# A change to a kernel

A Trainium2 kernel in raw Bass. Each change is traced through the code before it is run; then its result is given, and at the end why.

## The inputs

The reference program's inputs, by name, type and shape:

~~~text
x: float32 [6250, 128]
src: int32 [100000]
dst: int32 [100000]
edge_attr_32: float32 [100000, 32]
L0_gnn_l0_W0: float32 [128, 128]
L0_gnn_l0_b0: float32 [128]
L0_gnn_l0_W1: float32 [128, 128]
L0_gnn_l0_b1: float32 [128]
L0_gnn_l0_mbn_g: float32 [128]
L0_gnn_l0_mbn_b: float32 [128]
L0_gnn_l0_bn_g: float32 [128]
L0_gnn_l0_bn_b: float32 [128]
L0_gnn_l1_W0: float32 [128, 128]
L0_gnn_l1_b0: float32 [128]
L0_gnn_l1_W1: float32 [128, 128]
L0_gnn_l1_b1: float32 [128]
L0_gnn_l1_mbn_g: float32 [128]
L0_gnn_l1_mbn_b: float32 [128]
L0_gnn_l1_bn_g: float32 [128]
L0_gnn_l1_bn_b: float32 [128]
L1_gnn_W_self: float32 [4, 128, 128]
L1_gnn_W_neigh: float32 [4, 128, 128]
L1_gnn_bias: float32 [4, 128]
L2_gnn_W_message: float32 [128, 160]
L2_gnn_W_node: float32 [128, 128]
L2_gnn_W1: float32 [128, 256]
L2_gnn_b1: float32 [128]
L2_gnn_ln1_g: float32 [128]
L2_gnn_ln1_b: float32 [128]
L2_gnn_W2: float32 [128, 128]
L2_gnn_b2: float32 [128]
L2_gnn_ln2_g: float32 [128]
L2_gnn_ln2_b: float32 [128]
L2_gnn_ln_g: float32 [128]
L2_gnn_ln_b: float32 [128]
L3_gnn_W1: float32 [128, 128]
L3_gnn_b1: float32 [128]
L3_gnn_W2: float32 [128, 128]
L3_gnn_b2: float32 [128]
~~~

## The kernel

This version passes the check below. Parts that the changes do not touch are left out, as marked.

~~~python
# ... lines 1 to 3 stand in the diff
F32 = mybir.dt.float32
F16 = mybir.dt.float16
BF16 = mybir.dt.bfloat16
F8 = mybir.dt.float8e4
I32 = mybir.dt.int32
ALU = mybir.AluOpType
ACT = mybir.ActivationFunctionType
AX = mybir.AxisListType.X
AXY = mybir.AxisListType.XY
P = 128
D = 128
N = 6250
E = 100000
DE = 32
EPS = 1e-5
SRC_W = 128
NS = -(-N // SRC_W)
US = 7
NP = NS * SRC_W
STRIP = US * SRC_W
NU = NP // STRIP
HALF = STRIP // 2
assert NP == NU * STRIP
PAIR = 2 * P
NT = -(-NP // PAIR)
NL = 2 * NT
SU = STRIP // 2
TU = NT * P
# ... lines 32 to 36 left out
COLS = 784
# ... lines 38 to 42 left out
WD = 4
# ... lines 44 to 49 left out
NHALF = 2 * NU
NQUAD = NBATCH * NBW // 4
NSUP = 196
PIECE = NSUP // (2 * NHALF)
# ... lines 54 to 59 stand in the diff
GH = GT // GU
GCAP = GT * P
NGH = GU * US
LN_SCALE = 12
CH = HALF
NCH = NP // CH
LASTCH = N - (NCH - 1) * CH
class Sem:
    def __init__(self, handle):
        self.h = handle
        self.base = 0
    def at(self, value):
        return self.base + value
# ... lines 73 to 80 left out
class Core:
    def __init__(self, nc, ctx):
        self.nc = nc
        self.ctx = ctx
        self.sems = {}
        self.spare = []
        self.path = ""
        self.n = 0
    def sem(self, name, fresh=False):
        if name not in self.sems and self.spare and not fresh:
            self.sems[name] = self.spare.pop()
        elif name not in self.sems:
            self.sems[name] = Sem(self.ctx.enter_context(self.nc.semaphore(name + self.path)))
        return self.sems[name]
# ... lines 95 to 97 left out
    def retire(self, **totals):
        for name, n in totals.items():
            one = self.sems.pop(name)
            one.base += n
            self.spare.append(one)
    def advance(self, **totals):
        for name, n in totals.items():
            self.sems[name].base += n
# ... lines 106 to 109 left out
        later = [one for one in [*self.sems.values(), *self.spare] if one not in bases]
        for one in later:
            one.base = 0
        for one, base in bases.items():
# ... lines 114 to 118 left out
    fill, ones_set = k.sem("fill"), k.sem("ones_set")
# ... lines 120 to 132 left out
    g.affine_select(out=k.gather[:, :, :], in_=k.gather[:, :, :], compare_op=ALU.is_equal, fill=0.0, base=0,
                    pattern=[[-1, NCH], [1, NCH]], channel_multiplier=0)
# ... lines 135 to 137 left out
        g.affine_select(out=k.spread[:, :, :], in_=k.spread[:, :, :], compare_op=ALU.not_equal, fill=1.0,
                        base=-32 * i, pattern=[[-1, NCH], [0, D]], channel_multiplier=1
                        ).then_inc(ones_set.h, 1)
    for m in (k.id16, k.idb, k.idf):
        g.affine_select(out=m[:, :], in_=m[:, :], compare_op=ALU.not_equal, fill=1.0, base=0,
                        pattern=[[-1, P]], channel_multiplier=1)
    g.affine_select(out=k.tri[:, :], in_=k.tri[:, :], compare_op=ALU.is_gt, fill=0.0, base=0,
                    pattern=[[-1, P]], channel_multiplier=1).then_inc(k.sem("const_ok").h, 1)
# ... lines 146 to 152 left out
        def sb(name, shape, dt):
            return own.enter_context(nc.sbuf_tensor(name, shape, dt))
# ... lines 155 to 167 left out
        ones = sb("ones_w", [P, 1], F32)
# ... lines 169 to 174 left out
        rows = sb("rows_w", [P, NROW, COLS], I32)
# ... lines 176 to 193 left out
        turned = [ps(f"turned{i}", [P, 1024], BF16) for i in range(4)]
# ... lines 195 to 199 left out
        e_in, e_pads, e_out = k.sem("e_in"), k.sem("e_pads"), k.sem("e_out")
        iotas, chain, row_in = k.sem("iotas"), k.sem("w_chain"), k.sem("w_rows")
# ... lines 202 to 207 left out
        table = k.edge_pairs.rearrange("(p c) t -> p (c t)", c=COLS)
# ... lines 209 to 279 left out
                def link(ins):
                    done[0] += 1
                    ins.then_inc(chain.h, 1)
                    dve.wait_ge(chain.h, chain.at(done[0]))
# ... lines 284 to 508 left out
    k.retire(x_in0=16, x_in1=16, x_in2=16, x_in3=32, x_pad=1, x_T=NGRP, x_copied=NGRP, stat_ok=4, std_ok=4, inv_ok=4,
             y_ok=NL, n_hi=4, n_lo=4, y_out=80, e_in=96, e_pads=2, e_out=32, iotas=3, w_rows=1, firsts_T=2, rows_ok=1,
             offs_ok=NWG, w_count=NWG, chunk_in=16, pair_ok=2, spill_out=32, edge_ok=1, judged=1, seen_ok=3,
             seen_sum=1, loc_ok=6, loc_T=5, loc_out=1)
def build_tables(k):
    nc = k.nc
    with ExitStack() as own:
        def sb(name, shape, dt):
            return own.enter_context(nc.sbuf_tensor(name, shape, dt))
        def ps(name, shape, dt):
            return own.enter_context(nc.psum_tensor(name, shape, dt))
        S = sb("S", [P, 2, NBW, SRC_W], BF16)
# ... lines 521 to 524 left out
        ones = sb("ones_b", [P, 1], F32)
        n_spill = sb("n_spill", [1, 1], I32)
# ... lines 527 to 530 left out
        degr = sb("degr", [NS, P], F32)
        pair = [ps(f"quad{i}", [P, 1024], F32) for i in range(3)]
        deg = ps("deg", [P, 512], F32)
        hots, batch_used, filled, moved = k.sem("hots"), k.sem("batch_used"), k.sem("filled"), k.sem("moved_q")
        stored = [k.sem("stored0"), k.sem("stored1")]
        turn_sp = k.sem("b_turn_sp")
# ... lines 537 to 542 stand in the diff
                sp.wait_ge(set_ok.h, set_ok.at(2))
                sp.dma_start(k.table[:, :, NP // 2:TU].rearrange("b l u -> l b u"),
                             empty[:, :].unsqueeze(1).to_broadcast([P, NS, TU - NP // 2])).then_inc(empty_out.h, 16)
                units = stage[:, :, :, :].rearrange("p s b c -> p (s b c)").bitcast(F16).rearrange(
                    "p (s b u) -> p s b u", s=2, u=SU)
                for s in range(NU):
                    for u0, u1 in ((0, SU),) if s < NU - 1 else ((0, SU // 2), (SU // 2, SU)):
                        sp.wait_ge(moved.h, moved.at((2 * s + (1 if u1 < SU else 2)) * NQUAD))
# ... lines 551 to 564 stand in the diff
                nc.gpsimd.memset(ones[:, :], 1.0).then_inc(set_ok.h, 1)
                nc.gpsimd.memset(empty[:, :], 0.0).then_inc(set_ok.h, 1)
            @block.vector
            def _(dve):
# ... lines 569 to 605 left out
                V.tensor_reduce(k.spilled[:, 1:2], excess[:, :], AX, ALU.max).then_inc(g_step.h, 1)
                dve.wait_ge(g_step.h, g_step.at(4))
                V.tensor_scalar(k.spilled[:, 1:2], k.spilled[:, 1:2], GCAP + 0.5, None, ALU.is_gt).then_inc(g_step.h, 1)
                dve.wait_ge(g_step.h, g_step.at(5))
                V.tensor_tensor(k.spilled[:, 0:1], k.spilled[:, 0:1], k.spilled[:, 1:2], ALU.max).then_inc(g_step.h, 1)
# ... lines 611 to 613 left out
                V.tensor_scalar(n_spill[:, :], k.spilled[0:1, 0:1], float(E), None, ALU.mult).then_inc(n_out.h, 1)
            @block.scalar
            def _(act):
                A = nc.scalar
                for h in range(NHALF):
                    b = h // 2 % 2
                    if h % 2 == 0 and h >= 4:
                        act.wait_ge(stored[b].h, stored[b].at(h // 4 * 16))
                    for q in range(NQUAD):
                        act.wait_ge(filled.h, filled.at(h * NQUAD + q + 1))
                        to = h % 2 * HALF + q * 4 * WD
                        A.activation(
                            stage[:, b, :, to:to + 4 * WD].rearrange("p b (w d) -> p w b d", d=WD),
# ... lines 627 to 632 stand in the diff
                for h in range(NHALF):
# ... lines 634 to 651 left out
                pe.wait_ge(deg_ok.h, deg_ok.at(1))
                pe.wait_ge(moved.h, moved.at(NHALF * NQUAD))
                T.transpose(pair[0][0:NS, 0:P], degl[:, :], k.idf[:, :]).then_inc(deg_T.h, 1)
                pe.wait_ge(judge.h, judge.at(1))
                T.matmul(pair[1][:, 0:1], k.avg[:, :], k.spilled[:, 1:2], start=True, stop=True).then_inc(judge.h, 1)
                for m in range(4):
                    mm = T.matmul(pair[2][:, m * NWG:(m + 1) * NWG], k.idf[:, 32 * m:32 * m + 1].to_broadcast([P, P]),
# ... lines 659 to 665 stand in the diff
def exponents(V, link, top, scales):
    bits, scale, inverse = top.bitcast(I32), scales[0].bitcast(I32), scales[1].bitcast(I32)
    link(V.tensor_scalar(top, top, 2.0 ** -60, None, ALU.max))
# ... lines 669 to 783 stand in the diff
    straight += [(f"self{i}", w["L1_gnn_W_self"][i]) for i in range(4)]
    straight += [(f"neigh{i}", w["L1_gnn_W_neigh"][i]) for i in range(4)]
    turned = [("msg", w["L2_gnn_W_message"][:, 0:D]), ("node", w["L2_gnn_W_node"]),
              ("up_h", w["L2_gnn_W1"][:, 0:D]), ("up_m", w["L2_gnn_W1"][:, D:2 * D]), ("down", w["L2_gnn_W2"])]
    vectors = []
# ... lines 789 to 793 left out
    k.turned = [name for name, _ in turned]
    k.nv = len(vectors)
    k.W = {name: k.weights[:, i, :] for i, (name, _) in enumerate(straight + turned)}
# ... lines 797 to 799 left out
    w_in, v_in = k.sem("w_in"), k.sem("v_in")
# ... lines 801 to 804 left out
    k.w_in = 16 * len(loads)
# ... lines 806 to 809 left out
def layer_norm(k, src, dst, squares, gain=None, shift=None, add=False, edges=None, back=False):
# ... lines 811 to 815 left out
    def at(c):
        return slice(c * CH, (c + 1) * CH)
# ... lines 818 to 822 left out
            def _(sp):
                sp.dma_start(edges[0:3 * DE, :], k.ea_sums[0:3 * DE, ELEFT:ELEFT + NP]
                             ).then_inc(k.sem("easum_in").h, 16)
            @block.gpsimd
            def _(pool):
                nc.gpsimd.memset(edges[3 * DE:3 * DE + 1, :], 1.0)
# ... lines 829 to 928 left out
    k.advance(ln_mean=NCH, ln_centred=NCH, ln_squared=NCH, ln_var=NCH, ln_rooted=NW, ln_inverse=4 * NW, ln_middle=NW, ln_moved=NW,
              ln_spread=NCH, ln_final=NCH, ln_added=NCH if add else 0)
def product(k, terms, dst, func, bias, stats=False, tbuf=None, group=0, sums=False, lists=False):
# ... lines 932 to 936 left out
            def _(sp):
                load_turned(k, sp, tbuf, group, group)
                if sums:
                    sp.wait_ge(k.sem("sums_out0").h, k.sem("sums_out0").at(16 * (NU + 1)))
                    sp.wait_ge(k.sem("sums_out1").h, k.sem("sums_out1").at(16 * NU))
        if lists:
            @block.gpsimd
            def _(pool):
                last = pool.to_reg(2 * E)
                got = k.sem("g_lists", fresh=True)
                flat = k.edge_pairs.rearrange("(a b) t -> a (b t)", b=P)
                for n in range(US):
                    nc.gpsimd.indirect_dma_start(out=k.glist[:, n, :], out_offset=None, in_=flat,
                                                 in_offset=bass.IndirectOffsetOnAxis(k.gof[:, n:n + 1], 1),
                                                 bounds_check=last, oob_is_err=False).then_inc(got.h, 16)
        @block.tensor
        def _(pe):
            def body(c, b):
                pe.wait_ge(moved.h, moved.at(c + 1))
                for i, (w, v) in enumerate(terms):
                    mm = nc.tensor.matmul(k.bank[b][:, 0:CH], w, v[:, cols(c)], start=(i == 0),
                                          stop=(i == len(terms) - 1))
                mm.then_inc(summed.h, 1)
            chunk_pairs(pe, body)
        @block.scalar
        def _(act):
            act.sem_inc(moved.h, 2)
            def body(c, b):
                act.wait_ge(summed.h, summed.at(c + 1))
                nc.scalar.activation(dst[:, cols(c)], k.bank[b][:, 0:CH], func, bias=bias).then_inc(moved.h, 1)
            chunk_pairs(act, body)
        @block.vector
        def _(dve):
            if stats:
                for c in range(NCH):
                    n = CH if c < NCH - 1 else LASTCH
                    dve.wait_ge(moved.h, moved.at(2 + c + 1))
                    nc.vector.bn_stats(k.bn_stats[:, c, :], dst[:, c * CH:c * CH + n])
    k.advance(summed=NCH, moved=NCH + 2)
    if sums:
        k.retire(sums_out0=16 * (NU + 1), sums_out1=16 * NU)
# ... lines 978 to 996 left out
        def _(act):
            act.wait_ge(stat.h, stat.at(1))
            nc.scalar.activation(mv[:, 2:3], mv[:, 1:2], ACT.Sqrt, bias=k.eps[:, 0:1]).then_inc(bn_root.h, 1)
            with act.Fori(0, NU) as s:
                act.wait_ge(bn_scaled.h, bn_scaled.at(s + 1))
                at = cols(s, STRIP)
                nc.scalar.activation(v[:, at], v[:, at], ACT.Relu, bias=shift)
    k.advance(bn_stat=3, bn_root=1, bn_scaled=NU)
NBUF = 7
# ... lines 1006 to 1011 left out
def table_buffer(k, over_src=False, groups=2):
    return k.nc.sbuf_tensor(f"tbuf{k.next()}", [P, k.ring * 4 * SU if over_src else groups * 4 * TU], F16)
def load_piece(k, sp, tbuf, s, i, slot=None):
    t, lo, hi = PIECES[i]
    slot = i % NBUF if slot is None else slot
    at = slot * 4 * SU
    sp.dma_start(tbuf[:, at:at + (hi - lo) * SU].rearrange("p (b u) -> p b u", u=SU),
                 k.table[t * US + lo:t * US + hi, :, bass.ds(s * SU, SU)].rearrange("b l u -> l b u")
# ... lines 1020 to 1035 stand in the diff
            k.sem(f"table_in{h * 4 + b}").base += 16 * len([g for g in range(h, NSG, groups) if b < width(g)])
def split_and_pool(k, v, at, dst, factor, weight=None, own=None, load_factor=True, layer=None, keep=False):
    with table_buffer(k, True) as tbuf:
        split_rows(k, v, True, at, weight, own, tbuf, keep)
        pool_neighbours(k, dst, factor, own, tbuf, load_factor, v, layer, at, keep)
ROW_STORES = [(0, 4), (4, 7), (7, 10), (10, NSG)]
def store_rows(k, sp, rows, parity, b0, b1):
    sp.dma_start(k.hrows[parity][b0 * P:b1 * P, :].rearrange("(b p) f -> p b f", p=P),
                 rows[:, b0:b1, :, :].rearrange("p b a f -> p b (a f)")).then_inc(k.sem("hr_out").h, 16)
def split_rows(k, v, over_src, at, weight, own, tbuf, keep, store=False):
    nc = k.nc
    nb = NS if over_src else NL
    turned, hi_ok, lo_ok = k.sem("turned"), k.sem("hi_ok"), k.sem("lo_ok")
# ... lines 1049 to 1058 left out
        def _(sp):
            if over_src:
                for i in range(k.ring):
                    load_piece(k, sp, tbuf, 0, i)
            if keep:
                sp.dma_start(k.h_kept, v[:, :]).then_inc(k.sem("v_kept").h, 16)
            for a, b in ROW_STORES if store else ():
                sp.wait_ge(lo_ok.h, lo_ok.at(b))
                store_rows(k, sp, k.hs, 0, 4 * a, min(4 * b, NS))
# ... lines 1068 to 1080 left out
        def _(act):
            for g in range(ng):
                w, rows = min(4, nb - 4 * g), nodes(4 * g)
                act.wait_ge(turned.h, turned.at(g + 1))
                nc.scalar.activation(k.hs[0:rows, 4 * g:4 * g + w, 0, :],
                                     k.bank[g % 4][0:rows, 0:w * P].rearrange("p (a f) -> p a f", f=P), ACT.Copy,
                                     scale=scale[0:rows]).then_inc(hi_ok.h, 1)
# ... lines 1088 to 1101 left out
    k.advance(turned=ng, hi_ok=ng, lo_ok=ng)
def pool_neighbours(k, dst, factor, own, tbuf, load_factor, v, layer, at_scale, keep=False):
# ... lines 1104 to 1114 left out
        def _(sp):
            def piece(s, i):
                sp.wait_ge(used.h, used.at(s * NH + i + 1))
                sp.sem_inc(turn.h, 1)
                load_piece(k, sp, tbuf, s, i)
            for i in range(NBUF, NH):
                piece(0, i)
            with sp.Fori(1, NU) as s:
                for i in range(NH):
                    piece(s, i)
# ... lines 1125 to 1204 left out
    k.advance(table_used=NU * NH + NBUF, acc_full=NU, acc_read=2 * NU + 2)
    if load_factor:
        k.advance(fac_in=16)
    if layer is not None:
        k.advance(layer_summed=NCH, layer_moved=NCH + 2, v_kept=16 if keep else 0)
# ... lines 1210 to 1217 left out
    deg = k.deg
    deg_in, deg_step, deg_root, fac_out = k.sem("deg_in"), k.sem("deg_step"), k.sem("deg_root"), k.sem("fac_out")
# ... lines 1220 to 1222 left out
        V = nc.vector
        done = [0]
        def link(ins):
            done[0] += 1
            ins.then_inc(spot.h, 1)
            dve.wait_ge(spot.h, spot.at(done[0]))
# ... lines 1229 to 1262 left out
        def _(sp):
            def group(g, h, n):
                sp.wait_ge(used.h, used.at(g - 1))
                sp.sem_inc(turn.h, 1)
                load_turned(k, sp, tbuf, g, h, n)
            with sp.Fori(1, last // 2) as q:
                for h in range(2):
                    group(q * 2 + h, h, 4)
            group(last, 0, 1)
# ... lines 1272 to 1306 left out
    k.advance(turned_used=NSG, src_read=NSG + 2, deg_in=16, deg_step=4, deg_root=2, deg_seen=1, fac_out=32, spot=k.spot_links)
# ... lines 1308 to 1311 left out
AHEAD = 3
LATE = 5
def pool_with_features(k, dst, tbuf, ea):
    nc = k.nc
    NEA = 3 * DE + 1
    with ExitStack() as own:
        def sb(name, shape, dt):
            return own.enter_context(nc.sbuf_tensor(name + k.path, shape, dt))
        Z = sb("Z", [P, 2, NZ, EWIN], BF16)
# ... lines 1321 to 1328 stand in the diff
        a_in = [k.sem(f"table_in{b}") for b in range(4 * AHEAD)]
        used, acc_read = k.sem("turned_used"), k.sem("src_read")
# ... lines 1331 to 1341 left out
        with nc.Block() as block:
            @block.sync
            def _(sp):
                for g in range(1, NSG):
                    if g >= AHEAD:
                        sp.wait_ge(used.h, used.at(g - AHEAD + 1))
                    load_turned(k, sp, tbuf, g, g % AHEAD, width(g))
            @block.tensor
            def _(pe):
# ... lines 1351 to 1377 left out
                for g in range(NSG):
# ... lines 1379 to 1381 left out
                    for b in range(n):
                        slot = g % AHEAD * 4 + b
                        pe.wait_ge(a_in[slot].h, a_in[slot].at(g // AHEAD * 16 + 16))
                    counts = turned_view(tbuf, g % AHEAD, n)
                    for s in range(NU):
                        for j in range(2 * TILES[s][0], 2 * TILES[s][1]):
                            for part in range(2):
                                mm = T.matmul(acc[g % 2][:, 0:n * P], k.hs[:, j, part, :],
                                              counts[:, :, j // 2, :, j % 2],
# ... lines 1391 to 1401 stand in the diff
                    for s in range(NU):
                        for u in batches(g * NU + s):
# ... lines 1404 to 1414 left out
                    if g == 0:
                        dve.wait_ge(k.sem("c_in").h, k.sem("c_in").at(16))
                    V.scalar_tensor_tensor(dst[:, at], acc[g % 2][:, 0:n * P], k.scales[:, 1, 0:1], k.C[:, at],
                                           ALU.mult, ALU.mult).then_inc(acc_read.h, 1)
# ... lines 1419 to 1424 stand in the diff
                    b = n % 2
                    f = feat[:, b, :, :].rearrange("p c (i f) -> p (c i) f", f=DE)
                    hi, mid, lo = (eas[:, b, :, i * DE:(i + 1) * DE] for i in range(3))
# ... lines 1428 to 1434 left out
            def _(act):
                A = nc.scalar
# ... lines 1437 to 1447 left out
                def piece(n):
# ... lines 1449 to 1453 left out
                    A.activation(eas[:, b, :, 0:DE], f, ACT.Copy).then_inc(hi_ok.h, 1)
                    act.wait_ge(rest_ok.h, rest_ok.at(n + 1))
                    A.activation(eas[:, b, :, DE:2 * DE], rest[:, :, :], ACT.Copy).then_inc(mid_ok.h, 1)
                    if n + 2 < 2 * NHALF:
                        load(n + 2)
                def read(h, b, n=HALF):
                    act.wait_ge(z_used.h, z_used.at(min(h + 1, NHALF) * HZB))
                    to = sums if h < NHALF else left
                    if 0 < h < NHALF:
                        act.wait_ge(sums_out[1 - b].h, sums_out[1 - b].at((h + 1) // 2 * 16))
# ... lines 1464 to 1471 stand in the diff
                        read(h - 1, 1 - h % 2)
                    piece(2 * h + 1)
                read(NHALF - 1, 1)
                read(NHALF, 0, 2 * ELEFT)
# ... lines 1476 to 1481 stand in the diff
             ea_split=2 * NHALF, z_ok=NZB, z_used=NZB, ea_read=NHALF + 1, c_in=16)
    if k.path:
        k.retire(sums_out0=16 * (NU + 1), sums_out1=16 * NU)
def overflow(k, table, gather_at, scatter_at, width, values=None, dst=None, factor=False,
# ... lines 1486 to 1492 left out
    with ExitStack() as ctx:
        def sb(name, shape, dt):
            return ctx.enter_context(nc.sbuf_tensor(f"{name}{i}", shape, dt))
# ... lines 1496 to 1502 left out
        rows = sb("rows_g", [P, width], F32)
# ... lines 1504 to 1508 left out
        ones = sb("ones", [P, P], F32)
        turnb = sb("turnb", [P, 4, P], F32)
        bank = k.bank
# ... lines 1512 to 1671 left out
    k.advance(o_load=16 if kept is not None else 0, o_summed=NCH if layer is not None or times is not None else 0,
              o_moved=NCH if layer is not None or times is not None else 0, o_in=32, o_zero=NZERO, o_dve=NV * COLS, o_pe=2 * COLS,
              o_col=COLS + 1, o_rows=NKEEP + NS, o_kept=16 * NKEEP, o_set=1,
              o_back=16 * NS + 16 * len(rebuild or ()), o_T2=NKEEP + NS, o_add=NS, o_chain=2 * COLS)
def elu_stage(k, sums, bias, dst, out=None):
    nc = k.nc
    low, top, exped = k.sem("elu_low"), k.sem("elu_top"), k.sem("elu_exp")
    o_T, o_copied, o_out = k.sem("o_T"), k.sem("o_copied"), k.sem("o_out")
    full = NS - 1
    rows = sums[:, :].rearrange("p (b f) -> p b f", f=D)
# ... lines 1682 to 1708 left out
        def _(act):
            A = nc.scalar
            for s in range(NU):
                act.wait_ge(low.h, low.at(s + 1))
                A.activation(sums[:, strip(s)], sums[:, strip(s)], ACT.Relu, bias=bias)
                A.activation(dst[:, strip(s)], dst[:, strip(s)], ACT.Exp).then_inc(exped.h, 1)
# ... lines 1715 to 1727 left out
            def _(sp):
                for s in range(NU):
                    sp.wait_ge(o_copied.h, o_copied.at(2 * s + 2))
                    b1 = min((s + 1) * US, full)
                    sp.dma_start(out[s * STRIP:b1 * P, :].rearrange("(b p) f -> p b f", p=P), rows[:, s * US:b1, :]
                                 ).then_inc(o_out.h, 16)
                sp.dma_start(out[full * P:N, :], rows[0:N - full * P, full, :]).then_inc(o_out.h, 16)
                sp.wait_ge(o_out.h, o_out.at(16 * (NU + 1)))
    k.advance(elu_low=NU, elu_top=NU, elu_exp=NU)
# ... lines 1737 to 1752 left out
def layer_chain(k, kind, v, dst, layers, at_scale, tbuf, factor=None, out=None):
# ... lines 1754 to 1761 left out
    summed, moved, ready = k.sem("layer_summed"), k.sem("layer_moved"), k.sem("layer_ready")
    low, exped, top, own_ok = k.sem("elu_low"), k.sem("elu_exp"), k.sem("elu_top"), k.sem("own_ok")
# ... lines 1764 to 1767 left out
    turned = {(l, s): l * NU + j for l in range(L) for j, s in enumerate(TURNS)}
# ... lines 1769 to 1784 left out
        def sb(name, shape, dt):
            return own_space.enter_context(nc.sbuf_tensor(f"{name}{k.next()}", shape, dt))
        rows = [k.hs] + ([sb("hs", [P, NS, 2, P], F16)] if L > 1 else [])
# ... lines 1788 to 1790 left out
        own = [k.own_scaled] + ([sb("own", [P, D], F32)] if conv else [])
# ... lines 1792 to 2067 left out
    k.advance(table_used=total, acc_full=L * DENSE, acc_read=chunks, row_in=16 if factor is not None or conv else 0,
              layer_summed=chunks if sage else 0, layer_moved=chunks if sage else 0,
              layer_ready=chunks if sage or conv else 0, z_full=2 * turns, z_hi=2 * turns, z_lo=2 * turns,
              hr_out=16 * (len(ROW_STORES) + turns), g_set=1, g_used=L * NGH, hot_ok=L * NGH, gdl_ok=1,
              g_got0=16 * GH * (-(-L * NGH // 2)), g_got1=16 * GH * (L * NGH // 2))
LAG_N1, LAG_D, LAG_N2, LAG_N3, LAG_Y, LAG_Z, LAG_H = 1, 2, 3, 4, 5, 6, 7
def update_nodes(k, agg, w, weight, at_scale, tbuf, store=False):
# ... lines 2075 to 2078 left out
        def sb(name, shape, dt):
            return own.enter_context(nc.sbuf_tensor(name + k.path, shape, dt))
# ... lines 2081 to 2106 left out
        def at(g):
            return slice(g * 512, g * 512 + width(g) * P)
# ... lines 2109 to 2126 left out
            def _(pool):
                nc.gpsimd.memset(mv[:, :, :, :], 1.0).then_inc(set_ok.h, 1)
                nc.gpsimd.memset(parts[:, :, :, :], 0.0).then_inc(set_ok.h, 1)
                nc.gpsimd.memset(ones[:, :], 1.0).then_inc(set_ok.h, 1)
# ... lines 2131 to 2262 left out
                def link(ins):
                    links[0] += 1
                    ins.then_inc(chain.h, 1)
                    dve.wait_ge(chain.h, chain.at(links[0]))
# ... lines 2267 to 2358 left out
def program(nc, w, out):
    with ExitStack() as ctx:
        k = Core(nc, ctx)
        def sb(name, shape, dt):
            return ctx.enter_context(nc.sbuf_tensor(name, shape, dt))
# ... lines 2364 to 2379 left out
        k.edge_pairs = nc.dram_tensor("edge_pairs", [P * COLS, 2], I32).ap()
# ... lines 2381 to 2405 left out
        k.hs = sb("hs", [P, NL, 2, P], F16)
        k.edge_loc = sb("edge_loc", [P, NSUP, 4, 2], BF16)
        with ExitStack() as lists:
# ... lines 2409 to 2414 stand in the diff
        k.deg = sb("deg_rows", [NS, 3, P], F32)
        k.bank = [ctx.enter_context(nc.psum_tensor(f"acc{i}", [P, 512], F32)) for i in range(8)]
# ... lines 2417 to 2427 stand in the diff
    k.gdl_missing = True
    with ExitStack() as ctx:
        def big(name):
            return ctx.enter_context(nc.sbuf_tensor(f"{name}{k.next()}", [P, NP], F32))
        def rest(*args, **named):
            if spilled:
                overflow(k, *args, **named)
        if spilled:
            with nc.sbuf_tensor("A_tmp", [P, NP], F32) as k.A:
# ... lines 2437 to 2445 stand in the diff
             rebuild=((k.ea_sums[0:DE, ELEFT:ELEFT + NP], A[0:DE, :]),
                      (k.ea_sums[DE:3 * DE, ELEFT:ELEFT + NP], A[2 * DE:4 * DE, :]),
                      (k.ea_sums[3 * DE:3 * DE + 1, ELEFT:ELEFT + NP], A[DE:DE + 1, :])))
# ... lines 2449 to 2462 left out
        if not spilled:
            k.glist = ctx.enter_context(nc.sbuf_tensor("glist", [P, US, 2 * GT], I32))
            k.gdl = ctx.enter_context(nc.sbuf_tensor("gdl", [P, US, GT], BF16))
# ... lines 2466 to 2522 left out
~~~

## The check

Each version is built for the chip and then run in the instruction-level simulator with its race detector on. The run must end, and the outputs must be finite and agree with the reference within bounds. A version can fail by a data race, a semaphore race, a deadlock, NaN or inf, wrong values, a read of memory that it has not written, or a refusal by the build. The simulator fills memory that was never written with NaN and refuses most reads of bytes that still belong to an earlier tile.

## Change 1, to the kernel above

~~~diff
--- before.py
+++ after.py
@@ -1,3 +1,4 @@
+import math
 from contextlib import ExitStack
 import concourse.bass as bass
 from concourse import mybir
@@ -54,6 +55,8 @@
 ELEFT = 48
 EWIN = 128
 assert NHALF * NBATCH * NBW * WD == NP and NSUP == 2 * NHALF * PIECE and NSUP * 512 == P * COLS
+FIRST_UNITS = (NU - 1) * SU
+assert FIRST_UNITS % P == 0
 GB0 = (NU - 1) * US
 GT = 18
 GU = 3
@@ -537,6 +540,7 @@
         deg_out, deg_T, deg_ok = k.sem("deg_out"), k.sem("deg_T"), k.sem("deg_ok")
         g_step = k.sem("b_gather")
         set_ok, empty_out, judge, n_out = k.sem("b_set"), k.sem("empty_out"), k.sem("b_judge"), k.sem("n_out")
+        verdict_out = k.sem("verdict_out")
         with nc.Block() as block:
             @block.sync
             def _(sp):
@@ -551,14 +555,14 @@
                         sp.sem_inc(turn_sp.h, 1)
                         sp.dma_start(k.table[:, :, s * SU + u0:s * SU + u1].rearrange("b l u -> l b u"),
                                      units[:, s % 2, :, u0:u1]).then_inc(stored[s % 2].h, 16)
-                sp.wait_ge(n_out.h, n_out.at(1))
-                sp.dma_start(k.spill_n, n_spill[:, :]).then_inc(empty_out.h, 16)
-                sp.wait_ge(deg_ok.h, deg_ok.at(2))
-                sp.dma_start(k.degrees.rearrange("(p c) -> p c", c=P), degr[:, :]).then_inc(deg_out.h, 16)
-                sp.wait_ge(deg_out.h, deg_out.at(16))
-                sp.wait_ge(empty_out.h, empty_out.at(32))
+                    if s == NU - 2:
+                        sp.wait_ge(stored[0].h, stored[0].at(48))
+                        sp.wait_ge(stored[1].h, stored[1].at(48))
+                        load_turned(k, sp, [k.turned0], 0, 0, units=(0, FIRST_UNITS))
+                sp.wait_ge(empty_out.h, empty_out.at(16))
                 for b in range(2):
                     sp.wait_ge(stored[b].h, stored[b].at(16 * ((NU + 1 - b) // 2 + 1 - b)))
+                load_turned(k, sp, [k.turned0], 0, 0, units=(FIRST_UNITS, TU))
             @block.gpsimd
             def _(pool):
                 nc.gpsimd.iota(lane[:, :], [[0, 1]], base=0, channel_multiplier=GT, allow_small_or_imprecise_dtypes=True)
@@ -627,6 +631,12 @@
                             pair[(h * NQUAD + q) % 3][:, :].rearrange("p (t c) -> p t c", t=2)[:, :, 0:2 * NKEY
                                 ].rearrange("p t (w b d) -> p t w b d", w=2, d=WD), ACT.Copy,
                             saturate=False).then_inc(moved.h, 1)
+                act.wait_ge(deg_ok.h, deg_ok.at(2))
+                act.dma_start(k.degrees.rearrange("(p c) -> p c", c=P), degr[:, :]).then_inc(deg_out.h, 16)
+                act.wait_ge(n_out.h, n_out.at(1))
+                act.dma_start(k.spill_n, n_spill[:, :]).then_inc(verdict_out.h, 16)
+                act.wait_ge(deg_out.h, deg_out.at(16))
+                act.wait_ge(verdict_out.h, verdict_out.at(16))
             @block.tensor
             def _(pe):
                 T = nc.tensor
@@ -659,7 +669,9 @@
                                   k.off[:, :], start=True, stop=True, skip_group_check=True)
                 mm.then_inc(g_step.h, 1)
     k.retire(hots=NHALF * NBATCH, batch_used=NHALF * NBATCH, filled=NHALF * NQUAD, moved_q=NHALF * NQUAD, stored0=80,
-             stored1=48, b_turn_sp=NU + 1, deg_out=16, deg_T=1, deg_ok=2, b_set=2, empty_out=32, b_judge=4, n_out=1, b_gather=7)
+             stored1=48, b_turn_sp=NU + 1, deg_out=16, deg_T=1, deg_ok=2, b_set=2, empty_out=16, b_judge=4, n_out=1, b_gather=7,
+             verdict_out=16)
+    k.advance(table_in0=16, table_in1=16, table_in2=16, table_in3=16)
 BOUNDS = ("rows", "z0", "z1", "z2", "z3", "first")
 LN_TOP = 11.32
 EXP1 = 1 << 23
@@ -669,115 +681,119 @@
     link(V.tensor_scalar(inverse, bits, 0x7F800000, None, ALU.bitwise_and))
     V.tensor_scalar(scale, inverse, -1.0, float((2 * 127 + 14) * EXP1), ALU.mult, ALU.add)
     link(V.tensor_scalar(inverse, inverse, float(-14 * EXP1), None, ALU.add))
-def prepare(k, tbuf):
-    nc = k.nc
-    deg = k.deg
-    deg_in, deg_step, fac_out = k.sem("deg_in"), k.sem("deg_step"), k.sem("fac_out")
-    w_in, v_in, w_T, w_out = k.sem("w_in"), k.sem("v_in"), k.sem("w_T"), k.sem("w_out")
-    chain, sized, normed = k.sem("bound_chain"), k.sem("sized"), k.sem("normed")
-    nv = k.nv
+class Preparation:
+    def __init__(self, k, free):
+        def take(parts, shape):
+            n = math.prod(shape)
+            self.at, at = self.at + n, self.at
+            one = free[0:parts, at:at + n]
+            return one.rearrange("p (a f) -> p a f", f=shape[1]) if len(shape) > 1 else one
+        self.k = k
+        self.at = 0
+        nv = k.nv
+        self.sizes = take(P, (self.NG, D))
+        self.ones = take(P, (D,))
+        self.vabs = take(nv, (D,))
+        self.vmax = take(nv, (1,))
+        self.vdiag = take(nv, (nv,))
+        self.top = take(P, (len(BOUNDS),))
+        self.step = take(P, (4,))
+        self.jobs = [(k.raw[:, i, :], k.W[name]) for i, name in enumerate(k.turned) if name in k.W]
+        self.jobs.append((k.rows[:, :], k.vectors[:, 0:nv]))
+        self.crossed = [(k.raw[:, k.turned.index("msg"), :], k.W["cross"]), (k.raw_e[:, :], k.W["cross_e"][0:3 * DE])]
+        self.deg_in, self.deg_step, self.fac_out = k.sem("deg_in"), k.sem("deg_step"), k.sem("fac_out")
+        self.w_in, self.v_in, self.w_T, self.w_out = k.sem("w_in"), k.sem("v_in"), k.sem("w_T"), k.sem("w_out")
+        self.chain, self.sized, self.normed = k.sem("bound_chain"), k.sem("sized"), k.sem("normed")
+        self.links = 0
     G0, NG = 4, 10
-    jobs = [(k.raw[:, i, :], k.W[name]) for i, name in enumerate(k.turned) if name in k.W]
-    jobs.append((k.rows[:, :], k.vectors[:, 0:nv]))
-    crossed = [(k.raw[:, k.turned.index("msg"), :], k.W["cross"]), (k.raw_e[:, :], k.W["cross_e"][0:3 * DE])]
-    NJ = len(jobs)
-    G0, NG = 4, 10
-    NSTEP = 30
-    with ExitStack() as own:
-        def sb(name, shape, dt):
-            return own.enter_context(nc.sbuf_tensor(name + k.path, shape, dt))
-        sizes = sb("sizes", [P, NG, D], F32)
-        ones = sb("ones_p", [P, D], F32)
-        vabs = sb("vabs", [nv, D], F32)
-        vmax = sb("vmax", [nv, 1], F32)
-        vdiag = sb("vdiag", [nv, nv], F32)
-        top = sb("top_p", [P, len(BOUNDS)], F32)
-        step = sb("step_p", [P, 4], F32)
-        with nc.Block() as block:
-            @block.sync
-            def _(sp):
-                load_turned(k, sp, tbuf, 0, 0)
-            @block.gpsimd
-            def _(pool):
-                pool.wait_ge(deg_in.h, deg_in.at(16))
-                nc.gpsimd.affine_select(out=deg[:, 0, :], in_=deg[:, 0, :], compare_op=ALU.is_ge, fill=1.0, base=N - 1,
-                                        pattern=[[-1, P]], channel_multiplier=-P).then_inc(deg_step.h, 1)
-            @block.tensor
-            def _(pe):
-                T = nc.tensor
-                pe.wait_ge(w_in.h, w_in.at(k.w_in))
-                pe.wait_ge(v_in.h, v_in.at(16 * nv))
-                for i, (raw, to) in enumerate(jobs):
-                    if i >= 4:
-                        pe.wait_ge(w_out.h, w_out.at(i - 3))
-                    n = raw.shape[0]
-                    T.transpose(k.bank[i % 4][:, 0:n], raw, k.idf[0:n, 0:n]).then_inc(w_T.h, 1)
-                pe.wait_ge(w_out.h, w_out.at(NJ))
-                for i, (raw, to) in enumerate(crossed):
-                    T.matmul(k.bank[i][0:to.shape[0], 0:D], raw, k.W["up_m"], start=True, stop=True).then_inc(w_T.h, 1)
-                pe.wait_ge(sized.h, sized.at(1))
-                for i in range(0, NG, 4):
-                    n = min(4, NG - i)
-                    T.matmul(k.bank[4 + i // 4][:, 0:n * D], ones[:, :],
-                             sizes[:, i:i + n, :].rearrange("p n f -> p (n f)"), start=True, stop=True
-                             ).then_inc(normed.h, 1)
-                pe.wait_ge(sized.h, sized.at(2))
-                T.matmul(k.bank[7][:, 0:nv], ones[0:nv, :], vdiag[:, :], start=True, stop=True).then_inc(normed.h, 1)
-            @block.scalar
-            def _(act):
-                act.dma_start(deg[:, 0, :], k.degrees.rearrange("(p c) -> p c", c=P)).then_inc(deg_in.h, 16)
-                for i, (raw, to) in enumerate(jobs):
-                    act.wait_ge(w_T.h, w_T.at(i + 1))
-                    nc.scalar.activation(to, k.bank[i % 4][:, 0:raw.shape[0]], ACT.Copy).then_inc(w_out.h, 1)
-                for i, (raw, to) in enumerate(crossed):
-                    act.wait_ge(w_T.h, w_T.at(NJ + i + 1))
-                    nc.scalar.activation(to, k.bank[i][0:to.shape[0], 0:D], ACT.Copy).then_inc(w_out.h, 1)
-                act.wait_ge(deg_step.h, deg_step.at(2))
-                act.dma_start(k.factors[0].rearrange("(p c) -> p c", c=P), deg[:, 0, :]).then_inc(fac_out.h, 16)
-                act.wait_ge(fac_out.h, fac_out.at(16))
-                act.dma_start(k.C[:, :], k.factors[0:1, :].to_broadcast([P, NP])).then_inc(k.sem("c_in").h, 16)
-            @block.vector
-            def _(dve):
-                V = nc.vector
-                done = [0]
-                def link(ins):
-                    done[0] += 1
-                    ins.then_inc(chain.h, 1)
-                    dve.wait_ge(chain.h, chain.at(done[0]))
-                dve.wait_ge(w_in.h, w_in.at(k.w_in))
-                dve.wait_ge(v_in.h, v_in.at(16 * nv))
-                V.memset(ones[:, :], 1.0)
-                some = k.weights[:, G0:G0 + NG, :]
-                V.scalar_tensor_tensor(sizes[:, :, :], some, -1.0, some, ALU.mult, ALU.max).then_inc(sized.h, 1)
-                link(V.scalar_tensor_tensor(vabs[:, :], k.rows[:, :], -1.0, k.rows[:, :], ALU.mult, ALU.max))
-                link(V.tensor_reduce(vmax[:, :], vabs[:, :], AX, ALU.max))
-                V.tensor_scalar(vdiag[:, :], k.idf[0:nv, 0:nv], vmax[:, 0:1], None, ALU.mult).then_inc(sized.h, 1)
-                V.memset(k.scales[:, 0, 0:1], 2.0 ** LN_SCALE)
-                V.memset(k.scales[:, 1, 0:1], 2.0 ** -LN_SCALE)
-                V.memset(step[:, 0:1], LN_TOP)
-                for i in range(0, NG, 4):
-                    n = min(4, NG - i)
-                    dve.wait_ge(normed.h, normed.at(i // 4 + 1))
-                    V.tensor_reduce(k.norms[:, i:i + n], k.bank[4 + i // 4][:, 0:n * D].rearrange("p (n f) -> p n f", f=D),
-                                    AX, ALU.max)
-                dve.wait_ge(normed.h, normed.at(4))
-                link(V.tensor_copy(k.vtops[:, :], k.bank[7][:, 0:nv]))
-                V.scalar_tensor_tensor(top[:, 0:1], k.vtops[:, 4:5], 79.1, k.vtops[:, 5:6], ALU.mult, ALU.add)
-                V.tensor_scalar(top[:, 5:6], k.norms[:, 0:1], LN_TOP, None, ALU.mult)
-                for l in range(4):
-                    V.tensor_tensor(top[:, 1 + l:2 + l], k.norms[:, 6 + l:7 + l], step[:, 0:1], ALU.mult)
-                    if l < 3:
-                        link(V.tensor_tensor(step[:, 1:2], k.norms[:, 6 + l:7 + l], k.norms[:, 2 + l:3 + l], ALU.add))
-                        link(V.scalar_tensor_tensor(step[:, 0:1], step[:, 0:1], step[:, 1:2], k.vtops[:, 12 + l:13 + l],
-                                                    ALU.mult, ALU.add))
-                link(V.tensor_copy(step[:, 2:3], step[:, 0:1]))
-                n = len(BOUNDS)
-                exponents(V, link, top[:, :], [k.scales[:, i, 1:1 + n] for i in range(2)])
-                dve.wait_ge(deg_step.h, deg_step.at(1))
-                V.reciprocal(deg[:, 0, :], deg[:, 0, :]).then_inc(deg_step.h, 1)
-                k.bound_links = done[0]
-    k.advance(deg_in=16, deg_step=2, fac_out=16)
-    k.retire(bound_chain=k.bound_links, sized=2, normed=4, w_T=NJ + 2, w_out=NJ + 2, w_in=k.w_in, v_in=16 * nv)
+    def turn_weights(self, pe):
+        k = self.k
+        pe.wait_ge(self.w_in.h, self.w_in.at(k.w_in))
+        pe.wait_ge(self.v_in.h, self.v_in.at(16 * k.nv))
+        for i, (raw, to) in enumerate(self.jobs):
+            if i >= 4:
+                pe.wait_ge(self.w_out.h, self.w_out.at(i - 3))
+            n = raw.shape[0]
+            k.nc.tensor.transpose(k.bank[4 + i % 4][:, 0:n], raw, k.idf[0:n, 0:n]).then_inc(self.w_T.h, 1)
+    def cross_weights(self, pe):
+        k = self.k
+        pe.wait_ge(self.w_out.h, self.w_out.at(len(self.jobs)))
+        for i, (raw, to) in enumerate(self.crossed):
+            k.nc.tensor.matmul(k.bank[4 + i][0:to.shape[0], 0:D], raw, k.W["up_m"], start=True, stop=True
+                               ).then_inc(self.w_T.h, 1)
+    def sum_sizes(self, pe):
+        k, T = self.k, self.k.nc.tensor
+        pe.wait_ge(self.w_out.h, self.w_out.at(len(self.jobs) + 2))
+        pe.wait_ge(self.sized.h, self.sized.at(1))
+        for i in range(0, self.NG, 4):
+            n = min(4, self.NG - i)
+            T.matmul(k.bank[4 + i // 4][:, 0:n * D], self.ones,
+                     self.sizes[:, i:i + n, :].rearrange("p n f -> p (n f)"), start=True, stop=True
+                     ).then_inc(self.normed.h, 1)
+        pe.wait_ge(self.sized.h, self.sized.at(2))
+        T.matmul(k.bank[7][:, 0:k.nv], self.ones[0:k.nv], self.vdiag, start=True, stop=True).then_inc(self.normed.h, 1)
+    def move_weights(self, act):
+        k, A = self.k, self.k.nc.scalar
+        act.dma_start(k.deg[:, 0, :], k.degrees.rearrange("(p c) -> p c", c=P)).then_inc(self.deg_in.h, 16)
+        for i, (raw, to) in enumerate(self.jobs):
+            act.wait_ge(self.w_T.h, self.w_T.at(i + 1))
+            A.activation(to, k.bank[4 + i % 4][:, 0:raw.shape[0]], ACT.Copy).then_inc(self.w_out.h, 1)
+        for i, (raw, to) in enumerate(self.crossed):
+            act.wait_ge(self.w_T.h, self.w_T.at(len(self.jobs) + i + 1))
+            A.activation(to, k.bank[4 + i][0:to.shape[0], 0:D], ACT.Copy).then_inc(self.w_out.h, 1)
+    def spread_degrees(self, act):
+        k = self.k
+        act.wait_ge(self.deg_step.h, self.deg_step.at(2))
+        act.dma_start(k.factors[0].rearrange("(p c) -> p c", c=P), k.deg[:, 0, :]).then_inc(self.fac_out.h, 16)
+        act.wait_ge(self.fac_out.h, self.fac_out.at(16))
+        act.dma_start(k.C[:, :], k.factors[0:1, :].to_broadcast([P, NP])).then_inc(k.sem("c_in").h, 16)
+    def pad_degrees(self, pool):
+        k = self.k
+        pool.wait_ge(self.deg_in.h, self.deg_in.at(16))
+        k.nc.gpsimd.affine_select(out=k.deg[:, 0, :], in_=k.deg[:, 0, :], compare_op=ALU.is_ge, fill=1.0, base=N - 1,
+                                  pattern=[[-1, P]], channel_multiplier=-P).then_inc(self.deg_step.h, 1)
+    def bounds(self, dve):
+        k, V, nv = self.k, self.k.nc.vector, self.k.nv
+        top, step, normed, sized = self.top, self.step, self.normed, self.sized
+        def link(ins):
+            self.links += 1
+            ins.then_inc(self.chain.h, 1)
+            dve.wait_ge(self.chain.h, self.chain.at(self.links))
+        dve.wait_ge(self.w_in.h, self.w_in.at(k.w_in))
+        dve.wait_ge(self.v_in.h, self.v_in.at(16 * nv))
+        V.memset(self.ones, 1.0)
+        some = k.weights[:, self.G0:self.G0 + self.NG, :]
+        V.scalar_tensor_tensor(self.sizes, some, -1.0, some, ALU.mult, ALU.max).then_inc(sized.h, 1)
+        link(V.scalar_tensor_tensor(self.vabs, k.rows[:, :], -1.0, k.rows[:, :], ALU.mult, ALU.max))
+        link(V.tensor_reduce(self.vmax, self.vabs, AX, ALU.max))
+        V.tensor_scalar(self.vdiag, k.idf[0:nv, 0:nv], self.vmax, None, ALU.mult).then_inc(sized.h, 1)
+        V.memset(k.scales[:, 0, 0:1], 2.0 ** LN_SCALE)
+        V.memset(k.scales[:, 1, 0:1], 2.0 ** -LN_SCALE)
+        V.memset(step[:, 0:1], LN_TOP)
+        dve.wait_ge(self.deg_step.h, self.deg_step.at(1))
+        V.reciprocal(k.deg[:, 0, :], k.deg[:, 0, :]).then_inc(self.deg_step.h, 1)
+        for i in range(0, self.NG, 4):
+            n = min(4, self.NG - i)
+            dve.wait_ge(normed.h, normed.at(i // 4 + 1))
+            V.tensor_reduce(k.norms[:, i:i + n], k.bank[4 + i // 4][:, 0:n * D].rearrange("p (n f) -> p n f", f=D),
+                            AX, ALU.max)
+        dve.wait_ge(normed.h, normed.at(4))
+        link(V.tensor_copy(k.vtops[:, :], k.bank[7][:, 0:nv]))
+        V.scalar_tensor_tensor(top[:, 0:1], k.vtops[:, 4:5], 79.1, k.vtops[:, 5:6], ALU.mult, ALU.add)
+        V.tensor_scalar(top[:, 5:6], k.norms[:, 0:1], LN_TOP, None, ALU.mult)
+        for l in range(4):
+            V.tensor_tensor(top[:, 1 + l:2 + l], k.norms[:, 6 + l:7 + l], step[:, 0:1], ALU.mult)
+            if l < 3:
+                link(V.tensor_tensor(step[:, 1:2], k.norms[:, 6 + l:7 + l], k.norms[:, 2 + l:3 + l], ALU.add))
+                link(V.scalar_tensor_tensor(step[:, 0:1], step[:, 0:1], step[:, 1:2], k.vtops[:, 12 + l:13 + l],
+                                            ALU.mult, ALU.add))
+        link(V.tensor_copy(step[:, 2:3], step[:, 0:1]))
+        n = len(BOUNDS)
+        exponents(V, link, top, [k.scales[:, i, 1:1 + n] for i in range(2)])
+    def over(self):
+        k, n = self.k, len(self.jobs) + 2
+        k.advance(deg_in=16, deg_step=2, fac_out=16)
+        k.retire(bound_chain=self.links, sized=2, normed=4, w_T=n, w_out=n, w_in=k.w_in, v_in=16 * k.nv)
 def small_loads(k, w):
     straight = [("a0", w["L0_gnn_l0_W0"]), ("a1", w["L0_gnn_l0_W1"]), ("b0", w["L0_gnn_l1_W0"]),
                 ("b1", w["L0_gnn_l1_W1"]), ("g0", w["L3_gnn_W1"]), ("g1", w["L3_gnn_W2"])]
@@ -1020,16 +1036,16 @@
                  ).then_inc(k.sem(f"table_in{slot}").h, 16)
 def width(g):
     return min(4, NS - 4 * g)
-def load_turned(k, sp, tbuf, g, h, n=4):
+def group_of(tbuf, h):
+    return tbuf[h] if isinstance(tbuf, list) else tbuf[:, h * 4 * TU:(h + 1) * 4 * TU]
+def load_turned(k, sp, tbuf, g, h, n=4, units=(0, TU)):
     for b in range(n):
-        slot = h * 4 + b
         sp.dma_start_transpose(
-            tbuf[:, slot * TU:(slot + 1) * TU].rearrange("p (j l) -> p j l", l=P),
-            k.table[bass.ds(g * 4 + b, 1), :, :].rearrange("a l u -> (a l) u")
-            ).then_inc(k.sem(f"table_in{slot}").h, 16)
+            group_of(tbuf, h)[:, b * TU + units[0]:b * TU + units[1]].rearrange("p (j l) -> p j l", l=P),
+            k.table[bass.ds(g * 4 + b, 1), :, units[0]:units[1]].rearrange("a l u -> (a l) u")
+            ).then_inc(k.sem(f"table_in{h * 4 + b}").h, 16)
 def turned_view(tbuf, h, n):
-    return tbuf[:, h * 4 * TU:(h + 1) * 4 * TU].bitcast(F8).rearrange(
-        "p (b j l t) -> p b j l t", b=4, l=P, t=2)[:, 0:n]
+    return group_of(tbuf, h).bitcast(F8).rearrange("p (b j l t) -> p b j l t", b=4, l=P, t=2)[:, 0:n]
 def turned_done(k, groups=2):
     for h in range(groups):
         for b in range(4):
@@ -1321,8 +1337,9 @@
         feat = sb("feat", [P, 2, PIECE, 4 * DE], F32)
         rest = sb("rest", [P, PIECE * 4, DE], F32)
         eas = sb("eas", [P, 2, PIECE * 4, NEA], BF16)
+        ready = Preparation(k, dst[:, NP // 2:])
         free = k.raw[:, :, :].rearrange("p a b -> p (a b)")
-        left = feat[0:NEA, 0, 0, :]
+        left = k.own_scaled[0:NEA, :]
         sums, zeros = free[0:NEA, 0:HALF], free[:, HALF:].bitcast(BF16)
         acc = [k.bank[h] for h in range(2)]
         eab = [k.bank[2], k.bank[3]]
@@ -1391,11 +1408,19 @@
                                               start=(j == 0 and part == 0), stop=(j == NL - 1 and part == 1))
                         if s == NU - 1:
                             mm.then_inc(used.h, 1)
+                        if (g, s) == (0, 0):
+                            ready.turn_weights(pe)
+                        if (g, s) == (0, 1):
+                            ready.cross_weights(pe)
+                        if (g, s) == (0, 2):
+                            ready.sum_sizes(pe)
                         for u in batches(g * NU + s):
                             features(u)
             @block.vector
             def _(dve):
                 V = nc.vector
+                ready.bounds(dve)
+                dve.wait_ge(ready.w_T.h, ready.w_T.at(len(ready.jobs) + 2))
                 V.memset(free[:, HALF:], 0.0).then_inc(ea_set.h, 1)
                 locs = k.edge_loc[:, :, :, :].rearrange("p c i t -> p (c i) t")
                 for g in range(NSG):
@@ -1419,6 +1444,7 @@
             @block.gpsimd
             def _(pool):
                 G = nc.gpsimd
+                ready.pad_degrees(pool)
                 for b in range(2):
                     G.memset(eas[:, b, :, 3 * DE:], 1.0).then_inc(ea_set.h, 1)
                 for n in range(2 * NHALF):
@@ -1464,8 +1490,10 @@
                     A.activation(to[:, 0:n], eab[b][0:NEA, 0:n], ACT.Copy).then_inc(ea_read.h, 1)
                     act.wait_ge(ea_read.h, ea_read.at(h + 1))
                     act.dma_start(k.ea_sums[:, h * HALF:h * HALF + n], to[:, 0:n]).then_inc(sums_out[b].h, 16)
+                ready.move_weights(act)
                 load(0)
                 load(1)
+                ready.spread_degrees(act)
                 for h in range(NHALF):
                     piece(2 * h)
                     if h:
@@ -1476,6 +1504,7 @@
                 if k.path:
                     act.wait_ge(sums_out[0].h, sums_out[0].at(16 * (NU + 1)))
                     act.wait_ge(sums_out[1].h, sums_out[1].at(16 * NU))
+    ready.over()
     turned_done(k, AHEAD)
     k.advance(turned_used=NSG, src_read=NSG)
     k.retire(ea_in0=16 * NHALF, ea_in1=16 * (NHALF + 1), ea_set=3, ea_hi=2 * NHALF, ea_rest=2 * NHALF, ea_mid=2 * NHALF,
@@ -2409,6 +2438,8 @@
             k.win_low, k.win_key = (lists.enter_context(nc.sbuf_tensor(f"win_{n}", [P, NWIN, 2], BF16))
                                     for n in ("low", "key"))
             first_stage(k, w["x"], w["src"], w["dst"], small_loads(k, w))
+            turned0 = ExitStack()
+            k.turned0 = turned0.enter_context(nc.sbuf_tensor("early_turned", [P, 4 * TU], F16, side="right"))
             build_tables(k)
         k.bn_stats = sb("bn_stats", [P, NCH, 6], F32)
         k.bn_mv = sb("bn_mv", [P, 8], F32)
@@ -2417,11 +2448,12 @@
         left = nc.values_load(k.spill_n[0:1, 0:1], min_val=0, max_val=E)
         fork = k.state()
         with nc.If(left < 1):
-            network(k, w, out, False)
+            network(k, w, out, False, turned0)
         k.back_to(fork)
         with nc.Else():
-            network(k, w, out, True)
-def network(k, w, out, spilled):
+            k.turned0 = turned0.enter_context(nc.sbuf_tensor("early_turned_s", [P, 4 * TU], F16, side="right"))
+            network(k, w, out, True, turned0)
+def network(k, w, out, spilled, turned0):
     nc = k.nc
     k.path = "_s" if spilled else ""
     k.ring = NBUF if spilled else RING
@@ -2437,9 +2469,10 @@
                 overflow(k, w["edge_attr_32"], k.spill_edge, k.spill_src, DE + 1,
                          rebuild=((k.degrees.rearrange("(a c) -> a c", a=1), k.A[DE:DE + 1, :]),))
         k.B, k.C = (big(n) for n in "BC")
-        with table_buffer(k, groups=AHEAD) as tbuf:
-            prepare(k, tbuf)
+        with table_buffer(k, groups=AHEAD - 1) as later:
+            tbuf = [k.turned0] + [later[:, h * 4 * TU:(h + 1) * 4 * TU] for h in range(AHEAD - 1)]
             pool_with_features(k, k.B, tbuf, w["edge_attr_32"])
+        turned0.close()
         k.A, k.H = (big(n) for n in "AH")
         A, B, C, H, W, vec = k.A, k.B, k.C, k.H, k.W, k.vec
         rest(w["edge_attr_32"], k.spill_edge, k.spill_dst, DE + 1,
~~~

### Trace

1. The hunks in order.
- `FIRST_UNITS = (NU - 1) * SU` is added, with an assert.
- `build_tables`, sync: two partial transposing loads into `k.turned0` on `table_in0..3`. The `spill_n` and `degrees` stores leave this queue.
- `build_tables`, scalar: it takes those two stores, on `deg_out` and the new `verdict_out`. `retire` and `advance` change.
- `prepare` becomes class `Preparation`. Scratch moves into `dst[:, NP // 2:]`, banks into 4 to 7.
- `load_turned`, `group_of`, `turned_view`: list buffers and unit ranges.
- `pool_with_features`: preparation calls on five queues; `left` moves to `k.own_scaled`.
- `program`, `network`: `early_turned` with `side="right"`, a second name in the Else branch, and a two-group `later`.

2. Constants: NS = 49, NP = 6272, NU = 7, SU = 448, NT = 25, TU = 3200. `FIRST_UNITS` = 2688 = 21 * 128, so the assert holds. The second part is 2688:3200, 512 units, four blocks of 128. The destination offset `b * TU + 2688` is block j = 21 of the old `(j l)` layout, so the pieces tile the old destination exactly.

3. Are units 0:2688 in DRAM before the first transpose? Strips 0, 2, 4 put 48 on `stored0`; strips 1, 3, 5 put 48 on `stored1`. At `s == NU - 2` = 5, both waits for 48 need all six stores. Strip 6 is issued later, so nothing else can fill the count. Strip 6 writes 2688:3136 and `empty` writes 3136:3200, both disjoint from the first read.

4. Second transpose: `empty_out.at(16)`, `stored0` at 16 * (4 + 1) = 80, `stored1` at 16 * 3 = 48. Strip 6 stores twice on `stored0`: 48 + 32 = 80. Every byte read has landed. Could the added wait deadlock with scalar? Scalar's last stage waits are `stored0` at 48 (h = 12) and `stored1` at 32 (h = 10), met by stores already issued. No cycle.

5. `table_in` counts: each of slots 0 to 3 receives 16 + 16 with no wait between. `k.advance(table_in0=16, ...)` raises the base, so `a_in[slot].at(16)` means 32 for g = 0, the full sum of both DMAs. The g = 3 load waits `used.at(1)`, after tensor has consumed g = 0. `turned_done` counts g = 0 once more, which matches base + 16. The two branches start from the same fork state.

6. Stores moved to scalar: `deg_ok.at(2)` guards `degr`, and `n_out.at(1)` guards `n_spill`. Tensor's transpose for degrees waits all `moved`, which scalar has issued before its new waits, so scalar blocks nobody. Both DMAs have separate semaphores and are waited to 16 before the block ends. `empty_out` now totals 16, matching `retire`.

7. Transpose streams: both parts and later `load_turned` calls go out on SP. The Trainium skill's DMA page forbids two transposing streams in flight; here there is one. The degree and factor copies on the scalar queue are plain copies.

8. Preparation scratch: 3136 columns are free; 1280 + 128 + 128 + 1 + nv + 6 + 4 fits for nv up to 128. Vector writes `dst` at g = 6 first into columns 3072:3584, after `ready.bounds`, whose last `link` makes Vector wait for its own earlier instructions there. Tensor's reads of `sizes`, `ones` and `vdiag` are finished once `normed.at(4)` passes in `bounds`. The overlay is safe.

9. Banks: `acc` uses 0 and 1, `eab` 2 and 3, preparation 4 to 7. In `turn_weights`, job i waits `w_out.at(i - 3)`, so bank `4 + i % 4` is evacuated. `cross_weights` waits all jobs, and `sum_sizes` waits `w_out` at NJ + 2 before rewriting 4 and 5. With NG = 10 the matmuls are i = 0, 4, 8 plus one on bank 7, four `normed` increments. The unfinished group in bank 0 has its own bank, so `start` elsewhere clears none of its bits.

10. `k.raw` is overlaid by `sums` and `zeros`. Vector waits `w_T` at NJ + 2 before its memset of `free[:, HALF:]`, after all transposes and crosses have read `raw`. Scalar writes `sums` only after `move_weights`, which has waited the same count. Both overwrites are ordered.

11. Is there a cycle across queues? Scalar issues the degree DMA first, giving `deg_in`. Gpsimd then gives `deg_step` 1, and vector's reciprocal, now before the `normed` waits, gives 2. Scalar reaches `spread_degrees` after `move_weights`, whose `w_T` comes from tensor at (0,0) and (0,1). Tensor at (0,2) needs `w_out` and `sized`, both given without `normed`. The chain closes forward.

12. Could `features(u)` on tensor at (0,0) or (0,1) need vector's one-hots, which follow `bounds`? That would hang, as `normed` comes at (0,2). `batches` and `features` are left out. `LATE = 5` is printed as the lag constant next to `AHEAD`, and hooks at steps 0 to 2 lie below 5. No printed line shows a batch that early; the point stays open.

13. `left` as `k.own_scaled[0:NEA, :]`: 97 partitions, 96 of D = 128 columns used. Its store on `sums_out0` stays in flight on the unspilled path until `product(sums=True)`. `own_scaled` is a scale product for later pooling; its first writer is left out. No printed line writes it earlier.

14. `group_of` returns the whole `k.turned0` for h = 0. Slicing works as on any tensor; `turned_view` applies `.bitcast(F8)` to it without indexing, unlike the `later` slices. Whether the handle takes that is builder behaviour not printed. Width 4 * 3200 F16 becomes 25600 F8 bytes, which is 4 * 25 * 128 * 2, so the shape fits.

15. Else branch: `early_turned` is closed by the first branch's build, then `early_turned_s` takes the same right-side place, 25600 bytes. The writer used the old name: the address is the same if the right side is otherwise empty, and no other right-side tensor is printed, but the simulator refuses most reads of bytes that still belong to an earlier tile, so in this branch the same address is not enough for it. In network the three groups total 76800 bytes, as before. `build_tables` gains 25600; its total cannot be formed.

16. `over()`: `bound_chain` retires at `self.links`, counted while vector's queue was built; `sized` 2, `normed` 4, `w_T` and `w_out` NJ + 2 all match, and each has a final wait. `deg_in`, `deg_step` and `fac_out` advance as before.

17. Weighing: the riskiest new access is the early transpose read of the table, closed by the two waits at 48 and the final waits at 80, 48 and 16. Remaining doubts are the hidden `batches` start, space in `build_tables` and the handle's `bitcast`. No printed line yields a fault, so the forecast is a pass.

Verdict before the run: it passes the check (chance of passing: 70 in 100).

### Result

The version passed the check.

## Why change 1 passed

A near version failed with a data race:

~~~text
RaceCondition: Single-core race (core 0)
WRITE(tbuf6) without proper synchronization with prior op READ(feat) that updates x_in0 to 144, but this WRITE only waited on x_in0 >= 128. Both are SDMA packets (numbered per (queue, engine) ring, over the whole run, in the order their producers registered them): prior is packets on HWDGE queue of Activation (qActDynamicHW) engines 0 (#66 on engine 0); current is packets on HWDGE queue of SP (qSPDynamicHW) engines 0,1,2,3,4,5,6,7,8,9,10,11,12,13,14,15 (#127 on engine 0): different DMA queues, and nothing but a waited semaphore orders packets across queues. Remedy: wait the earlier DMA's semap [cut]
[cut]
~~~

From that version to this one:

~~~diff
--- before.py
+++ after.py
@@ -1340,5 +1340,5 @@
         ready = Preparation(k, dst[:, NP // 2:])
         free = k.raw[:, :, :].rearrange("p a b -> p (a b)")
-        left = feat[0:NEA, 0, 0, :]
+        left = k.own_scaled[0:NEA, :]
         sums, zeros = free[0:NEA, 0:HALF], free[:, HALF:].bitcast(BF16)
         acc = [k.bank[h] for h in range(2)]
~~~

The fragile place is the last scalar store in `pool_with_features`. `read(NHALF, 0, 2 * ELEFT)` sends `left` out on `sums_out[0]`, and the unspilled path leaves the block without waiting for it; `if k.path:` waits only on the spilled path. The next wait for that total is in `product` under `sums`.

In the near version `left` was `feat[0:NEA, 0, 0, :]`. `feat` is released with the function's `ExitStack`, and the message shows a later SP load writing `tbuf6` over it. The values fit a recycled semaphore: `x_in0` retired at 16, `sums_out0` adds 16 * 8 = 128, giving 144. The scalar wait at h = 13 reaches 16 + 112 = 128, one store short. Here `k.own_scaled` holds the data and is not released there, so new buffers cannot land on it.

The starting kernel also used `feat`. Its protection was likely placement: three groups took 76800 bytes below `Z` and `feat`, now two take 51200, while `A` and `H` refill 50176. `RING` and `NZ` are not printed, so the overlap is not derived exactly. The deciding rule, from the message, is that only a waited semaphore orders packets across queues.

On a chip. No chip run of this version is shown, and a pass in the simulator leaves that open.

The trace in hindsight. The forecast was right. Step 13 came closest: it saw the store still in flight, but did not say that `feat` is freed at the function's end, which is why `left` moved. Step 1 is false: "preparation calls on five queues"; there are four: tensor, vector, gpsimd and scalar. Step 17 named the table read as riskiest, while the near version's run points at the `left` store. Steps 12, 13, 14 and 15 rested on left-out lines or builder behaviour, and step 12 guessed from `LATE = 5`. The pass settles, for the build and simulator, the start of `batches`, the `bitcast` and the space in `build_tables`.

To carry over. When a change shrinks or moves scoped buffers, list every DMA still in flight when a scope closes and check whether its SBUF source outlives the wait on its full count, since an unchanged line may have been safe only by placement.
